# A change to a kernel

A Trainium2 kernel in raw Bass. Each change is traced through the code before it is run; then its result is given, and at the end why.

## The inputs

From the reference program:

~~~python
kernel_name = 'mk_macaron_d2_jaxref_r8_0972d0'
~~~

The reference program's inputs, by name, type and shape:

~~~text
L0_attn_u: float32 [1, 2048, 512]
L0_attn_Lambda_ri: float32 [64, 2]
L0_attn_p_ri: float32 [64, 2]
L0_attn_q_ri: float32 [64, 2]
L0_attn_Vc_ri: float32 [64, 64, 2]
L0_attn_Ct_ri: float32 [1, 64, 2]
L0_attn_Bp: float32 [64, 1]
L0_attn_D: float32 [1]
L0_attn_log_step: float32 [1]
L0_ffn_qweight: int32 [512, 384]
L0_ffn_weight_scale: float32 [512, 1]
L0_ffn_weight_zero_point: float32 [512, 1]
L0_ffn_bias: float32 [512]
L1_attn_Lambda_ri: float32 [64, 2]
L1_attn_p_ri: float32 [64, 2]
L1_attn_q_ri: float32 [64, 2]
L1_attn_Vc_ri: float32 [64, 64, 2]
L1_attn_Ct_ri: float32 [1, 64, 2]
L1_attn_Bp: float32 [64, 1]
L1_attn_D: float32 [1]
L1_attn_log_step: float32 [1]
L1_ffn_W_gate: float32 [1376, 512]
L1_ffn_W_up: float32 [1376, 512]
L1_ffn_W_down: float32 [512, 1376]
~~~

## The kernel

This version passes the check below. Parts that the changes do not touch are left out, as marked.

~~~python
from contextlib import ExitStack
from dataclasses import dataclass
import numpy as np
import concourse.bass as bass
from concourse import mybir
F32 = mybir.dt.float32
F32R = mybir.dt.float32r
I32 = mybir.dt.int32
BF16 = mybir.dt.bfloat16
ALU = mybir.AluOpType
ACT = mybir.ActivationFunctionType
AX = mybir.AxisListType
P = 128
ROWS = 2048
D = 512
F = 1376
NS = 64
EPS = 1e-5
TILES = ROWS // P
KT = D // P
FT = (F + P - 1) // P
CONST_COLUMNS = 5
BLK = 4
STATS_AHEAD, RSTD_AHEAD, NORM_AHEAD, XT_AHEAD, BIAS_AHEAD = 7, 6, 5, 4, 1
LN_SLOTS = 8
SECOND_AT = TILES + 2
XT_SLOTS = 4
EMB_SLOTS = 2
UNITS = 4
UTILES = 8
STEPS = UNITS * FT
PASSES = 2 * FT
WD_RING = 3
HALF_D = D // 2
S4, A22, A11, A12, S2, S1, S3 = range(7)
A21_RAW = S4
RAW_BLOCKS = 4
FIRST_OPERANDS, LAST_OPERANDS = (A11, S3 + 1), (S4, A22 + 1)
# ... lines 39 to 41 left out
READS = 7
HALF = KT // 2
# ... lines 44 to 47 left out
NPLUS = 8 * P
FOLD = NPLUS + 2 * KT
TABCOLS = FOLD + HALF
PARCOLS = BP0 + NS
@dataclass(frozen=True)
class Item:
    kind: str
    layer: int
    tile: int
    number: int
    x_from: tuple
def unit_tile(u, half, r):
    return UTILES * (u % 2) + 2 * r + half
def plan_items():
    items, last, counts = [], {}, {"light": 0, "prep": 0}
    def light(kind, layer, tile):
        n = counts["light"]
        items.append(Item(kind, layer, tile, n, last.get(tile, ("load", 0))))
        last[tile] = ("light", n + 1)
        counts["light"] = n + 1
    def prep(tile):
        items.append(Item("prep", 0, tile, counts["prep"], last[tile]))
        counts["prep"] += 1
    def ffn(u):
        for half in range(2):
            for r in range(BLK):
                last[unit_tile(u, half, r)] = ("ffn", UTILES * u + BLK * half + r + 1)
    for t in range(TILES):
        light("quant", 0, t)
    for t in range(TILES):
        light("conv", 0, t)
    after = {UTILES - 1 + p: (p,) for p in range(UTILES)}
    for t in range(TILES):
        light("quant", 0, t)
        for p in after.get(t, ()):
            prep(p)
    before_units = len(items)
    starts = {0: before_units}
    for t in range(UTILES, TILES):
        prep(t)
    ffn(0)
    starts[1] = len(items)
    for t in range(UTILES):
        light("conv", 1, t)
    for t in range(UTILES):
        prep(t)
    ffn(1)
    starts[2] = len(items)
    for t in range(UTILES, TILES):
        light("conv", 1, t)
    for t in range(UTILES, TILES):
        prep(t)
    starts[3] = len(items)
    return items, before_units, starts
ITEMS, PRE, UNIT_ITEMS = plan_items()
LIGHTS_BEFORE_UNITS = 3 * TILES
EMBEDDED = {0: 0, 1: UTILES, 2: UTILES, 3: 0}
STATS_OF_STEP = {u: {f: [] for f in range(FT)} for u in range(UNITS)}
for _u in range(UNITS - 1):
    for _e in range(EMBEDDED[_u]):
        STATS_OF_STEP[_u][_e].append(UNIT_ITEMS[_u] + _e)
    for _p in range(UTILES):
        _f = 7 + _p // 2 if EMBEDDED[_u] else 1 + _p
        STATS_OF_STEP[_u][_f].append(UNIT_ITEMS[_u] + EMBEDDED[_u] + _p)
PAIR_BEFORE_PASS = {-1: 0, 1: 1, 3: 2, 5: 3}
def pair_items(pair):
    u, s = pair // BLK, pair % BLK
    if u == 0:
        return [n for n in range(PRE) if ITEMS[n].kind == "prep" and ITEMS[n].number // 2 == pair]
    n = UNIT_ITEMS[u - 1] + EMBEDDED[u - 1] + 2 * s
    return [n, n + 1]
def is_light(n):
    return ITEMS[n].kind != "prep"
def tp_bank(n):
    if n < PRE:
        return n % 4
    if is_light(n):
        return 2
    s, i = (ITEMS[n].number % UTILES) // 2, ITEMS[n].number % 2
    return (2 if s % 2 == 0 else 0) + i
def embedded_item(u, e):
    return UNIT_ITEMS[u] + e
def build(nc, x_in, params, qweight, qshift, qrows, qbias, wgu, wdown, cos_in, sin_in, omega_in, table_in, out):
    with ExitStack() as ctx:
        cursor = [(nc.sbuf_base + 255) // 256 * 256]
        def overlay(name, shape, dt, at):
            return nc.alloc_sbuf_tensor_at(name, shape, dt, offset=at)
        def nbytes(shape):
            return (int(np.prod(shape[1:])) * 4 + 31) // 32 * 32
        def sb(name, shape, dt):
            at = cursor[0]
            cursor[0] += nbytes(shape)
            return overlay(name, shape, dt, at), at
        def sem(name):
            return ctx.enter_context(nc.semaphore(name))
        X, _ = sb("x_rows", [P, TILES, D], F32)
# ... lines 144 to 155 left out
        GU, _ = sb("gate_up", [P, 3, D], F32)
        TMP1, tmp1_at = sb("pair_work", [P, 3, D], F32)
        LN, _ = sb("normalised", [P, LN_SLOTS, D], F32)
# ... lines 159 to 170 left out
        saved_w = nc.dram_tensor("saved_weights", (FT, P, 2, 7, 2 * P), F32).ap()
        saved_wd = nc.dram_tensor("saved_down", (FT, P, 2, D), F32).ap()
        m1, u2, u3 = SNAP[:, 0, :], SNAP[:, 1, :], SNAP[:, 2, :]
        g0, u1, g1 = GU[:, 0, :], GU[:, 1, :], GU[:, 2, :]
        XF = [overlay(f"pair_first_{i}", [P, 2, P], F32, at) for i, at in enumerate((snap_at, tmp1_at))]
        XG = [overlay(f"pair_second_{i}", [P, 2, P], F32, at + 1024) for i, at in enumerate((snap_at, tmp1_at))]
        TS = [overlay(f"pair_sums_{i}", [P, 4, 2, P], F32, at + 2048) for i, at in enumerate((snap_at, tmp1_at))]
# ... lines 178 to 187 left out
        def scratch(name, shape, dt=F32):
            t = overlay(name, shape, dt, sc[0])
            sc[0] += nbytes(shape)
            return t
# ... lines 192 to 226 left out
        ONES, HALVES = 0, 1
        front = [ctx.enter_context(nc.psum_tensor(f"front{i}", [P, D], F32)) for i in range(4)]
        acc = [ctx.enter_context(nc.psum_tensor(f"acc{i}", [P, D], F32)) for i in range(BLK)]
        def sum_of(k, product):
            return front[(7 * k + product) % 2]
# ... lines 232 to 245 left out
        setup_dve = sem("setup_dve")
# ... lines 247 to 258 left out
        toeplitz_sum = sem("toeplitz_sum")
        toe_ready = sem("toe_ready")
# ... lines 261 to 273 left out
        norm_done = sem("norm_done")
# ... lines 275 to 302 left out
        pass_done = sem("down_pass_done")
        down_ready = sem("down_ready")
        pair_copied = sem("pair_copied")
        pair_hi = sem("pair_hi")
        pair_step = sem("pair_sums_made")
        pair_lo = sem("pair_lo")
        sums_hi = sem("pair_sums_hi")
        sums_lo = sem("pair_sums_lo")
        block = ctx.enter_context(nc.Block())
        x_v = x_in.rearrange("o (t p) d -> p (o t) d", p=P)
        out_v = out.rearrange("o (t p) d -> p (o t) d", p=P)
        LOADS_OF_X = {**{t: x_first_in[t // 2] for t in range(BLK)}, **{t: x_in_sem[t // BLK] for t in range(BLK, TILES)}}
        QUANTS_BEFORE = {0: 0, 2: TILES}
        def x_tile(t):
            return X[:, t:t + 1, :].rearrange("p o d -> p (o d)")
        def wait_rows(eng, n):
            source, count = ITEMS[n].x_from
            if source == "load":
                eng.wait_ge(LOADS_OF_X[ITEMS[n].tile], 16)
            elif source == "light":
                eng.wait_ge(light_updated, count)
            else:
                eng.wait_ge(ffn_updated, count)
        def wait_pass(eng, q):
            if q % FT == FT - 1:
                eng.wait_ge(down_ready, (q // FT + 1) * BLK)
            else:
                eng.wait_ge(pass_done, q // FT * (FT - 1) + q % FT + 1)
        def xt_buffers(n):
            l = ITEMS[n].number
            if n < PRE:
                return XTh[:, :, l % XT_SLOTS, :], XTl[:, :, l % XT_SLOTS, :], XT_SLOTS
            return XEh[:, :, l % EMB_SLOTS, :], XEl[:, :, l % EMB_SLOTS, :], EMB_SLOTS
        def sum_bank(n):
            l = ITEMS[n].number
            if n >= PRE:
                return front[3]
            return acc[l % 2] if l < TILES else acc[(l + 1) % (BLK - 1)]
        def quant_number(n):
            l = ITEMS[n].number
            return l if l < TILES else l - TILES
        def stats_step(dve, n):
            wait_rows(dve, n)
            if n >= LN_SLOTS:
                dve.wait_ge(norm_done, n - LN_SLOTS + 1)
            nc.vector.bn_stats(bnst[:, n % LN_SLOTS, :], x_tile(ITEMS[n].tile)).then_inc(stats_raw, 1)
        def aggregate_step(dve, n):
            dve.wait_ge(stats_raw, n + 1)
            nc.vector.bn_aggr(mv[:, n % LN_SLOTS, :], bnst[:, n % LN_SLOTS, :]).then_inc(stats_ready, 1)
        def rstd_step(pool, n):
            slot = n % LN_SLOTS
            pool.wait_ge(stats_ready, n + 1)
            nc.gpsimd.tensor_tensor(minus_mean[:, slot, :], mv[:, slot, 0:1], consts[:, 2:3], ALU.mult
                                    ).then_inc(mean_negated, 1)
            nc.gpsimd.tensor_tensor(veps[:, slot, :], mv[:, slot, 1:2], consts[:, 0:1], ALU.add).then_inc(eps_added, 1)
            pool.wait_ge(eps_added, n + 1)
            nc.gpsimd.tensor_tensor(rstd[:, slot, :], veps[:, slot, :], consts[:, 1:2], ALU.pow).then_inc(rstd_made, 1)
            pool.wait_ge(rstd_made, n + 1)
            pool.wait_ge(mean_negated, n + 1)
            nc.gpsimd.tensor_tensor(nmr[:, slot, :], minus_mean[:, slot, :], rstd[:, slot, :], ALU.mult
                                    ).then_inc(rstd_ready, 1)
        def norm_step(act, n):
            slot = n % LN_SLOTS
            if n >= LN_SLOTS:
                act.wait_ge(transposed, n - LN_SLOTS + 1)
            act.wait_ge(rstd_ready, n + 1)
            nc.scalar.activation(LN[:, slot, :], x_tile(ITEMS[n].tile), ACT.Identity, bias=nmr[:, slot, :],
                                 scale=rstd[:, slot, :]).then_inc(norm_done, 1)
        def transpose_step(pe, n):
            pe.wait_ge(norm_done, n + 1)
            o = front[tp_bank(n)]
            for j in range(KT):
                last = nc.tensor.transpose(o[:, j * P:(j + 1) * P], LN[:, n % LN_SLOTS, j * P:(j + 1) * P], ident[:])
            last.then_inc(transposed, 1)
        def bank(n):
            return front[tp_bank(n)][:, :].rearrange("p (j r) -> p j r", j=KT)
        def xt_hi_step(act, n):
            hi, _, slots = xt_buffers(n)
            l = ITEMS[n].number
            if l >= slots:
                act.wait_ge(acc_ready, l - slots + 1)
            act.wait_ge(transposed, n + 1)
            nc.scalar.activation(hi, bank(n), ACT.Copy).then_inc(xt_hi_done, 1)
        def xt_lo_step(dve, n):
            hi, lo, _ = xt_buffers(n)
            dve.wait_ge(xt_hi_done, ITEMS[n].number + 1)
            nc.vector.tensor_tensor(lo, bank(n), hi.bitcast(F32), ALU.subtract).then_inc(xt_ready, 1)
        def update_step(dve, n):
            dve.wait_ge(acc_ready, ITEMS[n].number + 1)
            xt = x_tile(ITEMS[n].tile)
            nc.vector.tensor_tensor(xt, sum_bank(n)[:], xt, ALU.add).then_inc(light_updated, 1)
        def operand(t, first, last, s):
            return t[:, first:last, :, s * P:(s + 1) * P]
        def pair_copies(act, pair):
# ... lines 397 to 399 left out
            if pair >= 2:
                act.wait_ge(pair_step, 4 * (pair - 1))
            if pair >= BLK and s == 0:
                act.wait_ge(front_read, READS * FT * (pair // BLK))
            nc.scalar.activation(XF[w][:], bank(a)[:, 0:2, :], ACT.Copy).then_inc(pair_copied, 1)
# ... lines 405 to 424 left out
        def pair_lows(dve, pair):
            s = pair % BLK
            a, b = pair_items(pair)
            nc.vector.tensor_tensor(operand(OPl, B11, B21 + 1, s), bank(a).rearrange("p (h j) r -> p h j r", h=2),
                                    operand(OPh, B11, B21 + 1, s).bitcast(F32), ALU.subtract).then_inc(pair_lo, 1)
            nc.vector.tensor_tensor(operand(OPl, B22, B22 + 1, s), bank(b)[:, 2:4, :].unsqueeze(1),
                                    operand(OPh, B22, B22 + 1, s).bitcast(F32), ALU.subtract).then_inc(pair_lo, 1)
        def sums_hi_step(act, pair):
            act.wait_ge(pair_step, 4 * pair + 4)
            nc.scalar.activation(operand(OPh, T1, T4N + 1, pair % BLK), TS[pair % 2][:], ACT.Copy).then_inc(sums_hi, 1)
        def sums_lo_step(pool, pair, which):
            s, w = pair % BLK, pair % 2
            pool.wait_ge(sums_hi, pair + 1)
            for i in which:
                nc.gpsimd.tensor_tensor(operand(OPl, T1 + i, T1 + i + 1, s), TS[w][:, i:i + 1, :, :],
                                        operand(OPh, T1 + i, T1 + i + 1, s).bitcast(F32), ALU.subtract
                                        ).then_inc(sums_lo, 1)
        def wait_pair_banks(eng, pair):
            eng.wait_ge(pair_lo, 2 * pair + 2)
        def second_of_pair(n):
            return n < PRE and ITEMS[n].kind == "prep" and ITEMS[n].number % 2 == 1
        HI, LO = 0, 1
        def flat(t, k, part, first, last):
            return t[:, k % 2, part, first:last, :].rearrange("p o c -> p (o c)")
        def weight_hi(act, k, first, last):
            if first == A22:
                act.wait_ge(w_in[k % 2], 16 * (k // 2 + 1))
            else:
                act.wait_ge(w_step, 4 * k + 4)
            nc.scalar.activation(flat(W, k, HI, first, last), flat(Wr, k, LO, first, last), ACT.Copy).then_inc(w_hi, 1)
        def weight_hi_raw(act, k):
            weight_hi(act, k, A22, A12 + 1)
        def weight_hi_sums(act, k):
            weight_hi(act, k, S2, S3 + 1)
            weight_hi(act, k, S4, S4 + 1)
        def raw_block(k, i):
            return flat(Wr, k, LO, i, i + 1)
        def weight_sums_a(dve, k):
            dve.wait_ge(w_in[k % 2], 16 * (k // 2 + 1))
            nc.vector.tensor_tensor(raw_block(k, S1), raw_block(k, A21_RAW), raw_block(k, A22), ALU.add).then_inc(w_step, 1)
            nc.vector.tensor_tensor(raw_block(k, S3), raw_block(k, A11), raw_block(k, A21_RAW), ALU.subtract
                                    ).then_inc(w_step, 1)
        def weight_sums_b(dve, k):
            dve.wait_ge(w_step, 4 * k + 2)
            nc.vector.tensor_tensor(raw_block(k, S2), raw_block(k, S1), raw_block(k, A11), ALU.subtract
                                    ).then_inc(w_step, 1)
            dve.wait_ge(w_step, 4 * k + 3)
            nc.vector.tensor_tensor(raw_block(k, S4), raw_block(k, A12), raw_block(k, S2), ALU.subtract
                                    ).then_inc(w_step, 1)
        def weight_lows(dve, k):
            dve.wait_ge(w_step, 4 * k + 4)
            for i, (first, last) in enumerate(((A22, A12 + 1), (S2, S3 + 1), (S4, S4 + 1))):
                dve.wait_ge(w_hi, 3 * k + i + 1)
                nc.vector.tensor_tensor(flat(W, k, LO, first, last), flat(Wr, k, LO, first, last),
                                        flat(W, k, HI, first, last).bitcast(F32), ALU.subtract).then_inc(w_ready, 1)
        def down_weight_hi(act, q):
            act.wait_ge(wd_in[q % WD_RING], 16 * (q // WD_RING + 1))
            nc.scalar.activation(WD[:, q % WD_RING, HI, :], WDr[:, q % WD_RING, LO, :], ACT.Copy).then_inc(wd_hi, 1)
        def down_weight_lo(pool, q):
            pool.wait_ge(wd_hi, q + 1)
            nc.gpsimd.tensor_tensor(WD[:, q % WD_RING, LO, :], WDr[:, q % WD_RING, LO, :],
                                    WD[:, q % WD_RING, HI, :].bitcast(F32), ALU.subtract).then_inc(wd_ready, 1)
        @block.sync
        def _(sp):
            sp.dma_start(par[:], params).then_inc(params_in, 16)
            def load_first_x(h):
                two = slice(2 * h, 2 * h + 2)
                sp.dma_start(X[:, two, :], x_v[:, two, :]).then_inc(x_first_in[h], 16)
            def load_quantised(j):
                sp.dma_start(qraw[:, j, :], qweight[:, j, :]).then_inc(quant_in[j], 16)
# ... lines 495 to 510 left out
            def load_raw(k):
                if k >= 2:
                    sp.wait_ge(m_ready, 7 * (k - 1))
                    sp.wait_ge(w_saved[k % 2], 16 * (k // 2))
                sp.dma_start(Wr[:, k % 2, LO, 0:RAW_BLOCKS, :].rearrange("p o c -> p (o c)"), wgu[:, k, :]
                             ).then_inc(w_in[k % 2], 16)
            def save_weights(k):
                sp.wait_ge(w_ready, 3 * (k + 1))
                sp.dma_start(saved_w[k].rearrange("p h o c -> p (h o c)"),
                             W[:, k % 2].rearrange("p h o c -> p (h o c)").bitcast(F32)).then_inc(w_saved[k % 2], 16)
            def load_raw_down(q):
                if q >= WD_RING:
                    wait_pass(sp, q - WD_RING)
                    sp.wait_ge(wd_saved[q % WD_RING], 16 * (q // WD_RING))
                sp.dma_start(WDr[:, q % WD_RING, LO, :], wdown[:, q, :]).then_inc(wd_in[q % WD_RING], 16)
            def save_down(q):
                sp.wait_ge(wd_ready, q + 1)
                sp.dma_start(saved_wd[q].rearrange("p h c -> p (h c)"),
                             WD[:, q % WD_RING].rearrange("p h c -> p (h c)").bitcast(F32)).then_inc(wd_saved[q % WD_RING], 16)
            def store(u, half, r0, r1):
                sp.wait_ge(ffn_updated, UTILES * u + BLK * half + r1)
                tiles = slice(unit_tile(u, half, r0), unit_tile(u, half, r1 - 1) + 1, 2)
                sp.dma_start(out_v[:, tiles, :], X[:, tiles, :]).then_inc(stored, 16)
# ... lines 534 to 558 left out
        def _(pool):
            TT = nc.gpsimd.tensor_tensor
# ... lines 561 to 571 left out
            def link(ins):
                chain[0] += 1
                ins.then_inc(setup_pool, 1)
                pool.wait_ge(setup_pool, chain[0])
            def col(c):
                return par[:, c:c + 1]
# ... lines 578 to 586 left out
            def dequant_lo(j):
                pool.wait_ge(dequant_hi, j + 1)
                TT(Ql[:, j, :], wq[:, j, :], Qh[:, j, :].bitcast(F32), ALU.subtract).then_inc(dequant_split, 1)
            rstd_step(pool, 0)
            rstd_step(pool, 1)
            dequant_lo(0)
            rstd_step(pool, 2)
            rstd_step(pool, 3)
            dequant_lo(1)
            for n in range(XT_SLOTS, RSTD_AHEAD):
                rstd_step(pool, n)
            def bias_step(n):
                pool.wait_ge(norm_done, n + 1)
                nc.gpsimd.tensor_tensor(x_tile(ITEMS[n].tile), x_tile(ITEMS[n].tile), biasB[:], ALU.add
                                        ).then_inc(bias_added, 1)
            NUMERATORS_AT = 1
            def numerators():
                pool.wait_ge(b_ready, 1)
                for a, (ur, ui) in enumerate(((CT_R, CT_I), (Q_R, Q_I))):
                    wide = lambda c: col(c).to_broadcast([P, 2])
                    TT(part[:, 0, :], vec[:, 0, :], wide(ur), ALU.mult)
                    TT(part[:, 1, :], vec[:, 1, :], wide(ui), ALU.mult)
                    TT(part[:, 2, :], vec[:, 1, :], wide(ur), ALU.mult)
                    link(TT(part[:, 3, :], vec[:, 0, :], wide(ui), ALU.mult))
                    TT(num_r[:, a, :], part[:, 0, :], part[:, 1, :], ALU.add)
                    link(TT(num_i[:, a, :], part[:, 2, :], part[:, 3, :], ALU.subtract))
                pool.wait_ge(rstd_ready, NUMERATORS_AT + RSTD_AHEAD + 1)
                for layer in range(2):
                    rows = slice(layer * NS, layer * NS + NS)
                    nr = num_r[rows, :, :].rearrange("p a b -> p (a b)")
                    ni = num_i[rows, :, :].rearrange("p a b -> p (a b)")
                    nc.gpsimd.tensor_copy(rhs1[rows, layer, 0:4], nr).then_inc(numer_ready, 1)
                    nc.gpsimd.tensor_copy(rhs1[rows, layer, 4:8], ni).then_inc(numer_ready, 1)
                    nc.gpsimd.tensor_copy(rhs2[rows, layer, 0:4], ni).then_inc(numer_ready, 1)
                    TT(rhs2[rows, layer, 4:8], nr, minus[rows, :].to_broadcast([NS, 4]), ALU.mult
                       ).then_inc(numer_ready, 1)
                    pool.wait_ge(numer_ready, (layer + 1) * 4)
            def invert(c):
                cols = slice(c * P, (c + 1) * P)
                pool.wait_ge(den_recip, c + 1)
                TT(Rr[:, cols], den_r[:, cols], tmp[:, cols], ALU.mult).then_inc(inv_den_ready, 1)
                TT(Ri[:, cols], den_i[:, cols], tmp[:, cols], ALU.mult).then_inc(inv_den_ready, 1)
            pool.wait_ge(bias_ready, 1)
            for n in range(BIAS_AHEAD):
                bias_step(n)
            for n in range(PRE):
                if n + RSTD_AHEAD < PRE:
                    rstd_step(pool, n + RSTD_AHEAD)
                if n + BIAS_AHEAD < PRE and ITEMS[n + BIAS_AHEAD].kind == "quant":
                    bias_step(n + BIAS_AHEAD)
                if n == NUMERATORS_AT:
                    numerators()
                if n == 2:
                    pool.wait_ge(den_squared, 2)
                    TT(mag[:], mag[:], tmp[:], ALU.add).then_inc(mag_ready, 1)
                if n in range(4, 4 + KT):
                    invert(n - 4)
                for later, which in ((3, (0, 1)), (2, (2, 3))):
                    if n + later < PRE and second_of_pair(n + later):
                        sums_lo_step(pool, ITEMS[n + later].number // 2, which)
                if n == PRE - 3:
                    down_weight_lo(pool, 0)
            def load_split(k, operands, product, arrived):
                if k >= STEPS:
                    return
                f, o = k % FT, slice(*operands)
                pool.wait_ge(m_ready, 7 * (k - 2) + product)
                if k - 2 < FT:
                    pool.wait_ge(w_saved[k % 2], 16 * ((k - 2) // 2 + 1))
                if k < 2 * FT:
                    pool.wait_ge(w_saved[f % 2], 16 * (f // 2 + 1))
                nc.gpsimd.dma_start(W[:, k % 2, :, o, :].rearrange("p h o c -> p h (o c)"),
                                 saved_w[f][:, :, o, :].rearrange("p h o c -> p h (o c)")).then_inc(arrived[k % 2], 16)
            def load_down(q):
                if q >= UNITS * PASSES:
                    return
                f = q % FT
                wait_pass(pool, q - WD_RING)
                if q - WD_RING < FT:
                    pool.wait_ge(wd_saved[q % WD_RING], 16 * ((q - WD_RING) // WD_RING + 1))
                if q < 2 * FT:
                    pool.wait_ge(wd_saved[f % WD_RING], 16 * (f // WD_RING + 1))
                nc.gpsimd.dma_start(WD[:, q % WD_RING].rearrange("p h c -> p (h c)"),
                                    saved_wd[f].rearrange("p h c -> p (h c)")).then_inc(wd_split_in[q % WD_RING], 16)
            def second_hidden(k):
                f, u = k % FT, k // FT
                pool.wait_ge(silu_done, 2 * k + 2)
                pool.wait_ge(front_read, READS * k + C22)
                if u:
                    pool.wait_ge(hid_ready, PASSES * (u - 1) + FT + f + 1)
                TT(H1[:, f, :], g1, u1, ALU.mult).then_inc(h1_made, 1)
            for u in range(UNITS):
# ... lines 679 to 693 left out
                for n in STATS_OF_STEP[u][FT - 1]:
                    rstd_step(pool, n)
                for j in range(-1, FT - 1):
                    load_down(PASSES * u + FT + j + WD_RING)
                    if u + 1 < UNITS and 1 <= j <= 2 * BLK:
                        sums_lo_step(pool, BLK * (u + 1) + (j - 1) // 2, (0, 1) if j % 2 else (2, 3))
        @block.scalar
        def _(act):
            def den_scale():
                act.wait_ge(coef_ready, 1)
                act.wait_ge(omega_in_sem, 16)
                nc.scalar.activation(den_r[:], om[:, 0, :], ACT.Copy, scale=small[:, 1:2]).then_inc(den_scaled, 1)
                nc.scalar.activation(den_i[:], om[:, 2, :], ACT.Copy, scale=small[:, 8:9]).then_inc(den_scaled, 1)
            def den_square():
                act.wait_ge(den_ready, 2)
                nc.scalar.activation(mag[:], den_r[:], ACT.Square).then_inc(den_squared, 1)
                nc.scalar.activation(tmp[:], den_i[:], ACT.Square).then_inc(den_squared, 1)
            def toe_round(layer):
                act.wait_ge(toe_ready, layer + 1)
                nc.scalar.activation(TOEh[layer][:], toe[:, layer, :], ACT.Copy).then_inc(toe_hi, 1)
            def dequant_round(j):
                act.wait_ge(dequant_ready, j + 1)
                nc.scalar.activation(Qh[:, j, :], wq[:, j, :], ACT.Copy).then_inc(dequant_hi, 1)
            act.wait_ge(const_ready, CONST_COLUMNS + 2)
            nc.scalar.activation(silu_warm[:], consts[:, 0:1], ACT.Silu)
            norm_step(act, 0)
            norm_step(act, 1)
            for j in range(2):
                dequant_round(j)
                xt_hi_step(act, j)
                norm_step(act, j + 2)
            act.wait_ge(rows_spread, 3)
            nc.scalar.activation(biasB[:], acc[1][:], ACT.Copy).then_inc(bias_ready, 1)
            dequant_round(2)
            dequant_round(3)
            xt_hi_step(act, 2)
            xt_hi_step(act, 3)
            norm_step(act, XT_SLOTS)
            den_scale()
            for n in range(PRE):
                m = n + XT_AHEAD
                if m < PRE and is_light(m):
                    xt_hi_step(act, m)
                elif m < PRE and second_of_pair(m):
                    pair_copies(act, ITEMS[m].number // 2)
                if n + NORM_AHEAD < PRE:
                    norm_step(act, n + NORM_AHEAD)
                if n + 3 < PRE and second_of_pair(n + 3):
                    sums_hi_step(act, ITEMS[n + 3].number // 2)
                if n == 1:
                    den_square()
                if n in (13, SECOND_AT + 6):
                    toe_round(0 if n == 13 else 1)
                if n == PRE - 6:
                    weight_hi_raw(act, 0)
                if n == PRE - 4:
                    weight_hi_sums(act, 0)
                    down_weight_hi(act, 0)
            def snapshot(k):
                act.wait_ge(m_ready, 7 * k + M1)
                nc.scalar.activation(m1, sum_of(k, M1)[:], ACT.Copy).then_inc(snap_done, 1)
            def silu(k, t, read):
                act.wait_ge(front_read, READS * k + read)
                nc.scalar.activation(t, t, ACT.Silu).then_inc(silu_done, 1)
            def hidden_hi(q, src):
                if q >= 2:
                    wait_pass(act, q - 2)
                nc.scalar.activation(Hh[:, q % 2, :], src, ACT.Copy).then_inc(hid_hi, 1)
            def second_hidden_hi(u, j):
                act.wait_ge(h1_made, FT * u + j + 1)
                hidden_hi(PASSES * u + FT + j, H1[:, j, :])
            for u in range(UNITS):
                for f in range(FT):
# ... lines 767 to 771 left out
                    if k + 1 < FT:
                        weight_hi_raw(act, k + 1)
                    for n in STATS_OF_STEP[u].get(f - 1, ()):
                        norm_step(act, n)
                    if k + 1 < FT:
                        weight_hi_sums(act, k + 1)
# ... lines 778 to 796 left out
        def _(dve):
            chain = [0]
            def link(ins):
                chain[0] += 1
                ins.then_inc(setup_dve, 1)
                dve.wait_ge(setup_dve, chain[0])
            V = nc.vector
            def col(c):
                return par[:, c:c + 1]
# ... lines 806 to 814 left out
            def dequantise(j):
                dve.wait_ge(quant_in[j], 16)
                link(V.tensor_scalar(qraw[:, j, :], qraw[:, j, :], qsh[:, 0:1], 63,
                                     ALU.logical_shift_right, ALU.bitwise_and))
                link(V.tensor_tensor(wq[:, j, :], qraw[:, j, :], acc[2][:], ALU.subtract))
                V.tensor_tensor(wq[:, j, :], wq[:, j, :], acc[3][:], ALU.mult).then_inc(dequant_ready, 1)
            def early_stats(n):
                stats_step(dve, n)
                aggregate_step(dve, n)
# ... lines 824 to 844 left out
            def denominators_re():
                dve.wait_ge(den_scaled, 2)
                link(V.scalar_tensor_tensor(out=den_r[:], in0=om[:, 1, :], scalar=nlr, in1=den_r[:],
                                            op0=ALU.mult, op1=ALU.add))
                V.scalar_tensor_tensor(out=den_r[:], in0=om[:, 2, :], scalar=col(LAM_I), in1=den_r[:],
                                       op0=ALU.mult, op1=ALU.add).then_inc(den_ready, 1)
            def denominators_im():
                V.scalar_tensor_tensor(out=den_i[:], in0=om[:, 1, :], scalar=nli, in1=den_i[:],
                                       op0=ALU.mult, op1=ALU.add).then_inc(den_ready, 1)
            def reciprocal(c):
                cols = slice(c * P, (c + 1) * P)
                dve.wait_ge(mag_ready, 1)
                V.reciprocal(tmp[:, cols], mag[:, cols]).then_inc(den_recip, 1)
            def cauchy_sum(a, b, ri):
                return kk[:, :, :, 4 * ri + 2 * a + b]
            plus = [tab[:, NPLUS + ri * KT:NPLUS + (ri + 1) * KT].unsqueeze(2).to_broadcast([P, KT, 2]) for ri in range(2)]
            w = [cm[:, i] for i in range(16)]
            def cmul(o_r, o_i, ar, ai, br, bi):
                V.tensor_tensor(w[12], ar, br, ALU.mult)
                V.tensor_tensor(w[13], ai, bi, ALU.mult)
                V.tensor_tensor(w[14], ar, bi, ALU.mult)
                link(V.tensor_tensor(w[15], ai, br, ALU.mult))
                V.tensor_tensor(o_r, w[12], w[13], ALU.subtract)
                link(V.tensor_tensor(o_i, w[14], w[15], ALU.add))
            def resolvent():
                dve.wait_ge(cauchy_ready, 1)
                dve.wait_ge(tables_in, 16)
                link(V.tensor_copy(kk[:].rearrange("p c l e -> p (c l e)"), acc[2][:, 0:KT * 16]))
                cmul(w[0], w[1], cauchy_sum(1, 1, 0), cauchy_sum(1, 1, 1), plus[0], plus[1])
                link(V.tensor_scalar(w[0], w[0], 1.0, None, ALU.add))
                V.tensor_tensor(w[2], w[0], w[0], ALU.mult)
                link(V.tensor_tensor(w[3], w[1], w[1], ALU.mult))
                link(V.tensor_tensor(w[2], w[2], w[3], ALU.add))
                link(V.reciprocal(w[3], w[2]))
                V.tensor_tensor(w[0], w[0], w[3], ALU.mult)
                link(V.scalar_tensor_tensor(out=w[1], in0=w[1], scalar=-1.0, in1=w[3], op0=ALU.mult, op1=ALU.mult))
            def roots():
                cmul(w[4], w[5], cauchy_sum(0, 1, 0), cauchy_sum(0, 1, 1), cauchy_sum(1, 0, 0), cauchy_sum(1, 0, 1))
                cmul(w[6], w[7], w[4], w[5], plus[0], plus[1])
                cmul(w[8], w[9], w[6], w[7], w[0], w[1])
                V.tensor_tensor(w[10], cauchy_sum(0, 0, 0), w[8], ALU.subtract)
                link(V.tensor_tensor(w[11], cauchy_sum(0, 0, 1), w[9], ALU.subtract))
                V.tensor_scalar(at_r[:], w[10], 2.0 / D, None, ALU.mult)
                link(V.tensor_scalar(at_i[:], w[11], 2.0 / D, None, ALU.mult))
            even, odd = fold[:, 4], fold[:, 5]
            def fold_roots():
                apart = tab[:, FOLD:FOLD + HALF].unsqueeze(2).to_broadcast([P, HALF, 2])
                r, r_, i, i_ = at_r[:, 0:HALF], at_r[:, HALF:KT], at_i[:, 0:HALF], at_i[:, HALF:KT]
                V.tensor_tensor(fold[:, 0], r_, apart, ALU.mult)
                link(V.tensor_tensor(fold[:, 1], i, i_, ALU.subtract))
                V.tensor_tensor(even, r, fold[:, 0], ALU.add)
                V.tensor_tensor(fold[:, 2], fold[:, 1], apart, ALU.mult)
                link(V.tensor_tensor(fold[:, 3], r_, fold[:, 0], ALU.subtract))
                link(V.tensor_tensor(odd, fold[:, 2], fold[:, 3], ALU.add))
            def twist(layer, parts=range(HALF)):
                for c in parts:
# ... lines 901 to 908 left out
                    if c < HALF - 1:
                        link(last)
                    else:
                        last.then_inc(twisted_ready, 1)
            def strip(layer):
                dve.wait_ge(toeplitz_sum, layer + 1)
                link(V.tensor_copy(toe[:, layer, :], acc[2 + layer][:]))
                link(V.tensor_tensor(toe[:, layer, 0:P], toe[:, layer, 0:P], tab[:, CAUSAL:CAUSAL + P], ALU.mult))
                V.scalar_tensor_tensor(out=toe[:, layer, 0:P], in0=tab[:, IDENT:IDENT + P], scalar=col(D_0 + layer),
                                       in1=toe[:, layer, 0:P], op0=ALU.mult, op1=ALU.add).then_inc(toe_ready, 1)
            def strip_lo(layer):
                dve.wait_ge(toe_hi, layer + 1)
                V.tensor_tensor(TOEl[layer][:], toe[:, layer, :], TOEh[layer][:].bitcast(F32),
                                ALU.subtract).then_inc(toe_split, 1)
            for n in range(PRE):
                if n + STATS_AHEAD < PRE:
                    stats_step(dve, n + STATS_AHEAD)
                if ITEMS[n].kind == "quant":
                    dve.wait_ge(bias_added, quant_number(n) + 1)
                if is_light(n):
                    update_step(dve, n)
                m = n + XT_AHEAD
                if m < PRE and is_light(m):
                    xt_lo_step(dve, m)
                elif m < PRE and second_of_pair(m):
                    pair_sums(dve, ITEMS[m].number // 2)
                    pair_lows(dve, ITEMS[m].number // 2)
                if n + STATS_AHEAD < PRE:
                    aggregate_step(dve, n + STATS_AHEAD)
                if n == 0:
                    denominators_re()
                if n == 1:
                    denominators_im()
                if n in range(3, 3 + KT):
# ... lines 943 to 947 left out
                if n == 10:
                    fold_roots()
                    twist(0)
                if n == SECOND_AT:
                    twist(1, (0,))
                if n == SECOND_AT + 2:
                    twist(1, (1,))
                if n in (14, SECOND_AT + 7):
                    strip_lo(0 if n == 14 else 1)
                if n in (13, SECOND_AT + 6):
                    strip(0 if n == 13 else 1)
                if n == PRE - 6:
                    weight_sums_a(dve, 0)
                if n == PRE - 5:
                    weight_sums_b(dve, 0)
                if n == PRE - 3:
                    weight_lows(dve, 0)
            def add(k, product, read, out, other):
                dve.wait_ge(m_ready, 7 * k + product)
                assert read in (C11, U2, T_SUM, U3, C22, C21, C12)
                V.tensor_tensor(out, sum_of(k, product)[:], other, ALU.add).then_inc(front_read, 1)
            def first_gate(k):
                dve.wait_ge(snap_done, k + 1)
                if k:
                    dve.wait_ge(hid_ready, (k - 1) // FT * PASSES + (k - 1) % FT + 1)
                add(k, M2, C11, g0, m1)
            def middle_sums_a(k):
                add(k, M6, U2, u2, m1)
            def middle_sums_b(k):
                dve.wait_ge(front_read, READS * k + U2)
                if k:
                    dve.wait_ge(h1_made, k)
                add(k, M5, T_SUM, g1, u2)
            def middle_sums_c(k):
                add(k, M7, U3, u3, u2)
                dve.wait_ge(front_read, READS * k + T_SUM)
                add(k, M7, C22, u1, g1)
            def first_hidden(k):
                dve.wait_ge(front_read, READS * k + U3)
                add(k, M4, C21, u3, u3)
                dve.wait_ge(front_read, READS * k + C21)
                dve.wait_ge(silu_done, 2 * k + 1)
                V.tensor_tensor(g0, u3, g0, ALU.mult).then_inc(first_made, 1)
            def second_gate(k):
                add(k, M3, C12, g1, g1)
            def hidden_lo(q, src):
                dve.wait_ge(hid_hi, q + 1)
                V.tensor_tensor(Hl[:, q % 2, :], src, Hh[:, q % 2, :].bitcast(F32), ALU.subtract).then_inc(hid_ready, 1)
            def ffn_update(u, half, r):
                dve.wait_ge(down_ready, UTILES * u + BLK * half + r + 1)
                xt = x_tile(unit_tile(u, half, r))
                V.scalar_tensor_tensor(out=xt, in0=acc[r][:], scalar=0.5, in1=xt, op0=ALU.mult, op1=ALU.add
                                       ).then_inc(ffn_updated, 1)
# ... lines 1001 to 1040 left out
        def _(pe):
            T = nc.tensor
            def multiply_zeros(times):
                for _ in range(times):
                    T.matmul(acc[0][:], zeros[:, 0:P], zeros[:, P:P + D], start=True, stop=True)
# ... lines 1046 to 1048 left out
            pe.wait_ge(spread_ready, 2)
            T.matmul(acc[2][:], spread[:, ONES, :], rows[:, 0, :], start=True, stop=True).then_inc(rows_spread, 1)
            T.matmul(acc[3][:], spread[:, HALVES, :], rows[:, 1, :], start=True, stop=True).then_inc(rows_spread, 1)
            pe.wait_ge(ident_in, 16)
            transpose_step(pe, 0)
            transpose_step(pe, 1)
            T.matmul(acc[1][:], spread[:, HALVES, :], rows[:, 2, :], start=True, stop=True).then_inc(rows_spread, 1)
            multiply_zeros(9)
            transpose_step(pe, 2)
            transpose_step(pe, 3)
            multiply_zeros(4)
            def products(n):
                it = ITEMS[n]
                xth, xtl, _ = xt_buffers(n)
                o_all = sum_bank(n)
                for j in range(KT):
                    if it.kind == "quant":
                        wh, wl, lo = Qh[:, j, :], Ql[:, j, :], 0
                        if it.number == 0 and j < HALF:
                            pe.wait_ge(dequant_split, j + 1)
                        if it.number == 0 and j >= HALF:
                            pe.wait_ge(dequant_split_last, j - HALF + 1)
                        if it.number == 1 and j == 0:
                            pe.wait_ge(bias_ready, 1)
                    else:
                        wh, wl, lo = TOEh[it.layer][:, 0:D - j * P], TOEl[it.layer][:, 0:D - j * P], j * P
                    o = o_all[:, lo:D]
                    T.matmul(o, xth[:, j, :], wh, start=(j == 0), stop=False)
                    T.matmul(o, xth[:, j, :], wl, start=False, stop=False)
                    last = T.matmul(o, xtl[:, j, :], wh, start=False, stop=(j == KT - 1))
                last.then_inc(acc_ready, 1)
            def cauchy():
                pe.wait_ge(inv_den_ready, 2 * KT)
                pe.wait_ge(numer_ready, 8)
                for c in range(KT):
                    o = acc[2][:, c * 16:(c + 1) * 16]
                    T.matmul(o, Rr[:, c * P:(c + 1) * P], rhs1[:].rearrange("p l e -> p (l e)"), start=True, stop=False)
                    last = T.matmul(o, Ri[:, c * P:(c + 1) * P], rhs2[:].rearrange("p l e -> p (l e)"),
                                    start=False, stop=True)
                last.then_inc(cauchy_ready, 1)
            def toeplitz(layer):
                pe.wait_ge(twisted_ready, layer + 1)
                pe.wait_ge(waves_in, 32)
                for c in range(HALF):
                    T.matmul(acc[2 + layer][:], A1[:, layer, c, :], cosT[:, c, :], start=(c == 0), stop=False)
                    last = T.matmul(acc[2 + layer][:], A2[:, layer, c, :], sinT[:, c, :], start=False,
                                    stop=(c == HALF - 1))
                last.then_inc(toeplitz_sum, 1)
            for n in range(PRE):
                l = ITEMS[n].number
                if is_light(n):
                    pe.wait_ge(xt_ready, l + 1)
                    if ITEMS[n].kind == "conv":
                        pe.wait_ge(toe_split, ITEMS[n].layer + 1)
                    if 2 <= l < TILES:
                        pe.wait_ge(light_updated, l - 1)
                    if l >= TILES:
                        pe.wait_ge(light_updated, l - 2)
                    products(n)
                else:
                    wait_pair_banks(pe, l // 2)
                if n + XT_AHEAD < PRE:
                    transpose_step(pe, n + XT_AHEAD)
                if n == 8:
                    cauchy()
                if n == 12:
                    toeplitz(0)
                if n == SECOND_AT + 4:
                    toeplitz(1)
            def down(q, rs):
                u, half, f = q // PASSES, q % PASSES // FT, q % FT
                pe.wait_ge(hid_ready, q + 1)
                if q < FT:
                    pe.wait_ge(wd_ready, q + 1)
                else:
                    pe.wait_ge(wd_split_in[q % WD_RING], 16 * ((q - FT) // WD_RING + 1))
                wh, wl = WD[:, q % WD_RING, HI, :], WD[:, q % WD_RING, LO, :]
                for r in rs:
                    if f == 0 and half:
                        pe.wait_ge(ffn_updated, UTILES * u + r + 1)
                    elif f == 0 and u:
                        pe.wait_ge(ffn_updated, UTILES * (u - 1) + BLK + r + 1)
                    elif f == 0:
                        pe.wait_ge(light_updated, LIGHTS_BEFORE_UNITS)
                        pe.wait_ge(toe_ready, 2)
                    hh, hl = Hh[:, q % 2, r * P:(r + 1) * P], Hl[:, q % 2, r * P:(r + 1) * P]
                    T.matmul(acc[r][:], hh, wh, start=(f == 0), stop=False)
                    T.matmul(acc[r][:], hh, wl, start=False, stop=False)
                    last = T.matmul(acc[r][:], hl, wh, start=False, stop=(f == FT - 1))
                    if f == FT - 1:
                        last.then_inc(down_ready, 1)
                if f < FT - 1 and rs[-1] == BLK - 1:
                    last.then_inc(pass_done, 1)
            def embedded_products(n):
                l = ITEMS[n].number
                pe.wait_ge(xt_ready, l + 1)
                pe.wait_ge(toe_split, ITEMS[n].layer + 1)
                if n in UNIT_ITEMS.values():
                    wait_pair_banks(pe, ITEMS[n - 1].number // 2 - 1)
                pe.wait_ge(light_updated, l)
                products(n)
            def embedded_transposes(n):
                if n in UNIT_ITEMS.values():
                    wait_pair_banks(pe, ITEMS[n - 1].number // 2 - 1)
                else:
                    pe.wait_ge(xt_ready, ITEMS[n].number)
                transpose_step(pe, n)
            def pair_transposes(pair):
                u, s = pair // BLK, pair % BLK
                if s == 0:
                    lights = sum(EMBEDDED[v] for v in range(u)) + LIGHTS_BEFORE_UNITS
                    pe.wait_ge(xt_ready, lights)
                    pe.wait_ge(light_updated, lights)
                    if u >= 2 and not EMBEDDED[u - 1]:
                        wait_pair_banks(pe, pair - 2)
                elif s == 1:
                    pe.wait_ge(front_read, READS * FT * u)
                else:
                    wait_pair_banks(pe, pair - 2)
                for n in pair_items(pair):
                    transpose_step(pe, n)
            ALL = list(range(BLK))
            def product(k, which, a, b):
                o = sum_of(k, which)[:]
                for j in range(2):
                    wh, wl = (W[:, k % 2, part, a, j * P:(j + 1) * P] for part in (HI, LO))
                    xh, xl = OPh[:, b, j, :], OPl[:, b, j, :]
                    T.matmul(o, wh, xh, start=(j == 0), stop=False)
                    T.matmul(o, wh, xl, start=False, stop=False)
                    last = T.matmul(o, wl, xh, start=False, stop=(j == 1))
                last.then_inc(m_ready, 1)
            for u in range(UNITS):
                for f in range(FT):
                    k, q = FT * u + f, PASSES * u + f
                    if f == 0:
                        pe.wait_ge(pair_lo, 2 * BLK * (u + 1))
                    if k < FT:
                        pe.wait_ge(w_ready, 3 * k + 1)
# ... lines 1187 to 1227 left out
def constants():
# ... lines 1229 to 1249 left out
    return {
        "cos_in": f(rows(cos)), "sin_in": f(rows(sin)), "omega_in": f(np.stack([1 - wr, 1 + wr, wi])),
        "table_in": f(table), "qshift": np.tile(np.array([0, 6, 0, 0], np.int32), P // 4).reshape(P, 1),
# ... lines 1253 to 1267 left out
    def blocks(w):
        return np.pad(w.T, ((0, 0), (0, pad))).reshape(KT, P, FT, P).transpose(1, 2, 0, 3)
# ... lines 1270 to 1279 left out
_INS = ["x_in", "params", "qweight", "qshift", "qrows", "qbias", "wgu", "wdown", "cos_in", "sin_in", "omega_in",
        "table_in"]
def kernel(**inputs):
    import concourse.bacc as _bacc
    from concourse.bass_utils import run_bass_kernel_spmd as _run
    nc = _bacc.Bacc("TRN2", target_bir_lowering=False, num_devices=1)
    arrays = layout(inputs)
    args = [nc.dram_tensor(n, arrays[n].shape, mybir.dt.from_np(arrays[n].dtype), kind="ExternalInput").ap()
            for n in _INS]
    args.append(nc.dram_tensor("out", (1, ROWS, D), F32, kind="ExternalOutput").ap())
    build(nc, *args)
    r = _run(nc, [arrays], core_ids=[0])
    return r.results[0]["out"]
~~~

## The check

Each version is built for the chip and then run in the instruction-level simulator with its race detector on. The run must end, and the outputs must be finite and agree with the reference within bounds. A version can fail by a data race, a semaphore race, a deadlock, NaN or inf, wrong values, a read of memory that it has not written, or a refusal by the build. The simulator fills memory that was never written with NaN and refuses most reads of bytes that still belong to an earlier tile.

## Change 1, to the kernel above

~~~diff
--- before.py
+++ after.py
@@ -21,7 +21,7 @@
 FT = (F + P - 1) // P
 CONST_COLUMNS = 5
 BLK = 4
-STATS_AHEAD, RSTD_AHEAD, NORM_AHEAD, XT_AHEAD, BIAS_AHEAD = 7, 6, 5, 4, 1
+STATS_AHEAD, RSTD_AHEAD, NORM_AHEAD, XT_AHEAD, BIAS_AHEAD = 8, 7, 6, 4, 2
 LN_SLOTS = 8
 SECOND_AT = TILES + 2
 XT_SLOTS = 4
@@ -74,13 +74,19 @@
                 last[unit_tile(u, half, r)] = ("ffn", UTILES * u + BLK * half + r + 1)
     for t in range(TILES):
         light("quant", 0, t)
-    for t in range(TILES):
+    for t in range(UTILES):
         light("conv", 0, t)
-    after = {UTILES - 1 + p: (p,) for p in range(UTILES)}
-    for t in range(TILES):
+    for t in range(UTILES // 2):
         light("quant", 0, t)
-        for p in after.get(t, ()):
-            prep(p)
+        light("conv", 0, UTILES + t)
+    for step in ("q4 c12 p0 q5 p1 c13", "q6 c14 p2 q7 p3 c15", "q8 q9 p4 q10 p5 q11", "q12 p6 q13 p7 q14 q15"):
+        for word in step.split():
+            if word[0] == "p":
+                prep(int(word[1:]))
+            else:
+                light({"q": "quant", "c": "conv"}[word[0]], 0, int(word[1:]))
+    assert all(i.x_from[0] == "load" or n - next(m for m, o in enumerate(items) if o.kind != "prep"
+               and o.number == i.x_from[1] - 1) >= STATS_AHEAD for n, i in enumerate(items))
     before_units = len(items)
     starts = {0: before_units}
     for t in range(UTILES, TILES):
@@ -118,9 +124,13 @@
     return [n, n + 1]
 def is_light(n):
     return ITEMS[n].kind != "prep"
+FIVE_BANKS_AT = SECOND_AT + 12
+SPARE = 4
 def tp_bank(n):
+    if n < FIVE_BANKS_AT:
+        return n % 4
     if n < PRE:
-        return n % 4
+        return (SPARE, *((FIVE_BANKS_AT + i) % 4 for i in range(4)))[(n - FIVE_BANKS_AT) % 5]
     if is_light(n):
         return 2
     s, i = (ITEMS[n].number % UTILES) // 2, ITEMS[n].number % 2
@@ -312,7 +322,6 @@
         x_v = x_in.rearrange("o (t p) d -> p (o t) d", p=P)
         out_v = out.rearrange("o (t p) d -> p (o t) d", p=P)
         LOADS_OF_X = {**{t: x_first_in[t // 2] for t in range(BLK)}, **{t: x_in_sem[t // BLK] for t in range(BLK, TILES)}}
-        QUANTS_BEFORE = {0: 0, 2: TILES}
         def x_tile(t):
             return X[:, t:t + 1, :].rearrange("p o d -> p (o d)")
         def wait_rows(eng, n):
@@ -339,8 +348,7 @@
                 return front[3]
             return acc[l % 2] if l < TILES else acc[(l + 1) % (BLK - 1)]
         def quant_number(n):
-            l = ITEMS[n].number
-            return l if l < TILES else l - TILES
+            return sum(1 for m in range(n) if ITEMS[m].kind == "quant")
         def stats_step(dve, n):
             wait_rows(dve, n)
             if n >= LN_SLOTS:
@@ -370,12 +378,14 @@
                                  scale=rstd[:, slot, :]).then_inc(norm_done, 1)
         def transpose_step(pe, n):
             pe.wait_ge(norm_done, n + 1)
-            o = front[tp_bank(n)]
+            o = transposed_in(n)
             for j in range(KT):
                 last = nc.tensor.transpose(o[:, j * P:(j + 1) * P], LN[:, n % LN_SLOTS, j * P:(j + 1) * P], ident[:])
             last.then_inc(transposed, 1)
+        def transposed_in(n):
+            return acc[BLK - 1] if tp_bank(n) == SPARE else front[tp_bank(n)]
         def bank(n):
-            return front[tp_bank(n)][:, :].rearrange("p (j r) -> p j r", j=KT)
+            return transposed_in(n)[:, :].rearrange("p (j r) -> p j r", j=KT)
         def xt_hi_step(act, n):
             hi, _, slots = xt_buffers(n)
             l = ITEMS[n].number
@@ -630,10 +640,12 @@
             for n in range(BIAS_AHEAD):
                 bias_step(n)
             for n in range(PRE):
-                if n + RSTD_AHEAD < PRE:
+                if n < TILES and n + RSTD_AHEAD < PRE:
                     rstd_step(pool, n + RSTD_AHEAD)
                 if n + BIAS_AHEAD < PRE and ITEMS[n + BIAS_AHEAD].kind == "quant":
                     bias_step(n + BIAS_AHEAD)
+                if n >= TILES and n + RSTD_AHEAD < PRE:
+                    rstd_step(pool, n + RSTD_AHEAD)
                 if n == NUMERATORS_AT:
                     numerators()
                 if n == 2:
@@ -730,6 +742,8 @@
             xt_hi_step(act, 3)
             norm_step(act, XT_SLOTS)
             den_scale()
+            for n in range(XT_SLOTS + 1, NORM_AHEAD):
+                norm_step(act, n)
             for n in range(PRE):
                 m = n + XT_AHEAD
                 if m < PRE and is_light(m):
@@ -921,12 +935,14 @@
                 V.tensor_tensor(TOEl[layer][:], toe[:, layer, :], TOEh[layer][:].bitcast(F32),
                                 ALU.subtract).then_inc(toe_split, 1)
             for n in range(PRE):
-                if n + STATS_AHEAD < PRE:
+                if n < TILES:
                     stats_step(dve, n + STATS_AHEAD)
                 if ITEMS[n].kind == "quant":
                     dve.wait_ge(bias_added, quant_number(n) + 1)
                 if is_light(n):
                     update_step(dve, n)
+                if n >= TILES and n + STATS_AHEAD < PRE:
+                    stats_step(dve, n + STATS_AHEAD)
                 m = n + XT_AHEAD
                 if m < PRE and is_light(m):
                     xt_lo_step(dve, m)
@@ -1105,8 +1121,9 @@
                     if l >= TILES:
                         pe.wait_ge(light_updated, l - 2)
                     products(n)
-                else:
-                    wait_pair_banks(pe, l // 2)
+                user = n if n + XT_AHEAD < FIVE_BANKS_AT else n - 1
+                if not is_light(user):
+                    wait_pair_banks(pe, ITEMS[user].number // 2)
                 if n + XT_AHEAD < PRE:
                     transpose_step(pe, n + XT_AHEAD)
                 if n == 8:
@@ -1131,6 +1148,7 @@
                     elif f == 0:
                         pe.wait_ge(light_updated, LIGHTS_BEFORE_UNITS)
                         pe.wait_ge(toe_ready, 2)
+                        pe.wait_ge(pair_lo, 2 * BLK)
                     hh, hl = Hh[:, q % 2, r * P:(r + 1) * P], Hl[:, q % 2, r * P:(r + 1) * P]
                     T.matmul(acc[r][:], hh, wh, start=(f == 0), stop=False)
                     T.matmul(acc[r][:], hh, wl, start=False, stop=False)
~~~

### Trace

1. The diff in order.
- Lookaheads become stats 8, rstd 7, norm 6, transpose 4, bias 2.
- `plan_items` reorders the lights and preps before the units, with an assert on distance.
- `FIVE_BANKS_AT` = 30 and `SPARE` are new. `tp_bank` cycles through acc[3] and the four front banks from item 30.
- `QUANTS_BEFORE` is dropped, and `quant_number` now counts quants.
- `transposed_in` feeds `transpose_step` and `bank`.
- Pool swaps bias and rstd from n = 16.
- ACT gains norm 5 in the prelude.
- DVE moves `stats_step` after the update from n = 16.
- PE waits on the pair of `user` (n or n-1).
- `down` gains a wait on `pair_lo` 8.

2. The new plan.
- Items 0-15 are q0-q15 and 16-23 are c0-c7.
- Items 24-31 are q0 c8 q1 c9 q2 c10 q3 c11.
- Items 32-37 are q4 c12 p0 q5 p1 c13, and 38-43 are q6 c14 p2 q7 p3 c15.
- Items 44-49 are q8 q9 p4 q10 p5 q11, and 50-55 are q12 p6 q13 p7 q14 q15.
- PRE is 56, with 48 lights.
- Distances to the source item: 24-16 = 8, 34-24 = 10, 46-32 = 14, 55-43 = 12. The minimum is 8, so the assert holds.

3. Can stats at distance 8 with 8 slots race or stall? `stats_step(n+8)` waits for `norm_done` n+1. That norm follows `rstd_ready` n+1, hence Pool's reads of mv and the aggregate's read of bnst in the slot. `rstd_step` reuses its slot after `stats_ready`, which inherits the same wait. LN slots are held by `transposed` n-7. At n = 16 item 24 needs light 16, and update 16 is now issued before the stats step. For n < 16 the sources are the loads of x (items 8-15) or items 0-7 (items 16-23), by then already updated. This closes.

4. Is there a cycle between engines?
- DVE iteration n needs ACT iteration n (xt_hi n+4), which needs PE iteration n (transpose n+4).
- That transpose needs norm n+4 from ACT iteration n-2, then rstd n+4 from Pool iteration n-3, then aggregate n+4 from DVE iteration n-4.
- Update n needs bias n, from Pool iteration n-2. The rstd before it on Pool needs nothing later than DVE iteration n-3.
- `numerators` waits for `rstd_ready` 9. Rstd 0-6 come from the prelude and 7 and 8 from iterations 0 and 1, so 9 is reached. The prelude's early stats are in lines left out.
- ACT's norm 5 in the prelude needs `rstd_ready` 6, and Pool's prelude issues rstd 5.
No cycle appears.

5. Bias accounting: prelude steps 0 and 1, then n+2 when it is a quant. `quant_number` for item 26 (q1) is 16+1 = 17, and the wait is 18. Bias steps run in item order, so 18 means item 26's own. Each waits for `norm_done` n+1, so bias does not overtake the norm's read. This closes.

6. Banks from item 30: 30 goes to acc[3], 31 to front2, 32 to front3, 33 to front0, 34 to front1, 35 to acc[3]. Previous users of the front banks: 31 follows 26, 32 follows 27, 33 follows 28, 34 follows 29. At PE iteration n the target n+4 replaces n-1, which is `user`. A light n-1 was covered by its `xt_ready` wait one iteration earlier. Prep 34 is covered at PE 35 by `pair_lo` 2, produced at DVE iteration 32. At the end, item 53's bank is not reused before the units. The front banks close.

7. Who used acc[3] before item 30? `sum_bank` gives acc[l%2] below 16 and acc[(l+1)%3] after, never acc[3]. However, `toeplitz(layer)` accumulates into `acc[2 + layer][:]`. `toeplitz(1)` runs at `n == SECOND_AT + 4`, PE iteration 22, and fills acc[3]. `strip(1)` runs at `SECOND_AT + 6`, DVE iteration 24: `link(V.tensor_copy(toe[:, layer, :], acc[2 + layer][:]))`. The write after the matmuls is in PE order. The DVE read must finish before transpose 30.

8. Does PE wait for that read? Transpose 30 is issued at PE iteration 26, after `products(26)`. The waits up to there:
- `xt_ready` 27: xt_lo of item 26, DVE iteration 22.
- `light_updated` l-2 = 24: update of item 23, DVE iteration 23.
- `toe_split`: item 25 is conv of layer 0, so only 1. Item 26 is a quant and has none.
- `user` = 25 is a light, so there is no pair wait.
- `norm_done` 31, followed next.
None reaches `strip(1)`, which comes in DVE iteration 24 after update 24, stats 32, xt_lo 28 and aggregate 32.

9. Could `norm_done` 31 carry it? Norm 30 is at ACT iteration 24, after xt_hi 28 and before `toe_round(1)` in that iteration, so the wait for `toe_ready` 2 comes later. It needs `rstd_ready` 31, from Pool iteration 23, which needs `stats_ready` 31, the aggregate at DVE iteration 22. Pool's bias 24 waits only for a norm. Nothing in this chain comes from DVE iteration 24.

10. The same question for acc[2] and `toeplitz(0)`: the first light sum in acc[2] is item 16, and its `light_updated` 14 also precedes `strip(0)` in DVE iteration 13. There `pe.wait_ge(toe_split, 1)` for a conv closes it. `down` likewise waits for `toe_ready` 2 before acc[3]. The new user of acc[3] has neither. After the DVE copy of acc[3] is enabled by `toeplitz_sum` 2, PE may run on through 24, 25 and 26 with that copy pending. The PE write and the DVE read touch the same bank and all partitions. The Trainium skill's PSUM page says a TensorE write and a VectorE read in one bank and quadrant need a semaphore, and that the chip does not arbitrate.

11. The other end of acc[3]: item 55 also lands there, and its products need `xt_ready` 48, implied by `light_updated` 48 in `down`. Prep item 40 (p2) sits in acc[3] too; its readers end before `pair_lo` 4 as far as printed, waited for at PE 41, and `down` waits for 8. The unit-phase front banks follow `pair_lo` 8 at f = 0. The body of `pair_copies` is partly left out.

12. Transposes into acc[3] are whole-bank with plain overwrite, and `products` never accumulates there. Shapes are [128, 512] F32, the same as front, so the operands are legal. XT slots: xt_hi of light l waits for `acc_ready` l-3, and that light's item is at or before PE iteration n. No hang arises.

13. Weighing: plan, slots, bias counts and five-bank rotation hold. The one open place is the first use of the spare bank, where transpose 30 at PE 26 overwrites acc[3] with no order against the `strip(1)` copy at DVE 24. If the copy lost the race, wrong values would follow, but the missing order is met first by a race detector. The forecast is a data race on acc[3].

Verdict before the run: it fails with a data race (chance of passing: 14 in 100).

### Result

The version failed with a data race.

~~~text
PsumBankConflict: PSUM bank conflict (core 0): PE WRITE(acc3) and the earlier DVE READ(acc3) both use PSUM bank 7, partitions 0-31, and nothing orders them: the earlier instruction is DVE instruction #209 and engine PE is only synchronized with DVE instructions through #201.
Prior Instruction I-3435 : DVE TensorCopy wait:S[toeplitz_sum]>=2 out=[dt.float32@toeplitz_f32_122_set+512:[[1024, 128], [1, 512]]] in=[dt.float32@acc3_set:[[512, 128], [1, 512]]]  update:S[setup_dve]++1
Current Instruction I-6092 :  PE Matmult wait:S[norm_done]>=31 out=[dt.float32@acc3_set:[[512, 128], [1, 128]]] in=[dt.float32@identity_65_set:[[128, 128], [1, 128]], dt.float32@normalised_64_set+3072:[[4096, 128], [1, 128]]] start_tensor_calc=True stop_tensor_calc=True is_transpose=True tile_size=(128, 128) tile_position=(0, 0) 
~~~

## Trying a fix

Step 8 found this: `transpose_step` at PE iteration 26 writes acc3 for item 30 (`norm_done` >= 31) while `strip(1)`'s `toeplitz_sum` >= 2 copy may still read it. PE knows DVE only through #201; the copy is #209. Item 30's transpose must wait for `toe_ready` 2.

~~~diff
--- before.py
+++ after.py
@@ -378,4 +378,6 @@
                                  scale=rstd[:, slot, :]).then_inc(norm_done, 1)
         def transpose_step(pe, n):
+            if n == FIVE_BANKS_AT:
+                pe.wait_ge(toe_ready, 2)
             pe.wait_ge(norm_done, n + 1)
             o = transposed_in(n)
~~~

`strip(1)` waits for its copy through `link` before the instruction that raises `toe_ready` to 2, so the wait orders the read before transpose 30. DVE iteration 24 needs only `toeplitz(1)` from PE 22, light 24's sum and transpose 28, all issued before PE 26, so no cycle arises. Later uses of acc3 follow in PE order behind their readers' semaphores. The remaining risk is a second fault in left-out lines, such as overlaid pair buffers now used earlier. Chance of passing: 80 in 100.

The patched version passed the check.

The pass confirms that `toe_ready` 2 orders the `strip(1)` copy before item 30's transpose, and that no deadlock or second fault shows; the patched version was not run on a chip. The wait cures the fault and keeps the new plan, lookaheads and five banks. It also holds PE until the two `toe` instructions after the copy finish, which the PSUM bank itself does not need. The forecast's overlay risk was a guess at left-out lines.

## Why change 1 failed

The Trainium skill's PSUM page decides it: a TensorE write and a VectorE read of one bank and quadrant must be ordered by a semaphore.

In the first kernel the read was protected: transposes stayed in the front banks, and the next user of acc[3], `down`, waits for `toe_ready` 2.

On a chip. The chip does not arbitrate, so an overlap there raises an error and can give wrong data, and an early overwrite would corrupt `toe`. That timing was not run.

The trace in hindsight. Steps 7 to 9 decided it, and they hold. The list in step 7 is not full: the start-up matmul of `rows[:, 1, :]` also fills acc[3], and `dequantise` reads it. Item 0's products need those dequantised weights, so these reads are over long before item 30 and the verdict stands. Step 10 rightly separates acc[2], where the `toe_split` wait of item 16 closes the same pattern. Step 4 rested in part on the left-out early stats, and step 11 on the body of `pair_copies`. The pass of the patched version settles, for the simulator, the doubts over the lookaheads, the bias counts, the rotation of five banks and a deadlock. No run named a second fault.

To carry over. When a change gives a PSUM bank a new user, list that bank's one-off setup users too, and check that a wait before the first new write covers their last access by another engine.
